# Causal attention layer followed by a Mamba-style layer with gated FFN

A Trainium2 kernel in raw Bass, and a series of changes to it. Each change is traced through the code, then its result is given.

The kernel runs a loop of NB iterations on every engine. In each one it normalises `x`, runs NH attention heads plus a second linear branch, normalises again, runs NPAIR pairs of state-space heads behind a short convolution, and ends with a gated feed-forward block in FT blocks. PE writes eight PSUM banks. Scalar and Vector copy them out and apply the functions, Pool computes `rstd`, `steps`, `x_w` and `sumsq`, and SP issues the resident loads. Heads and pairs alternate between two buffers chosen by `par`. All order across engines comes from counting semaphores that are never reset, so the thresholds that follow the loop are functions of `b`, and the `*_CREDITS` lists give some of them a starting count that stands for a buffer free at the start.

## The inputs

The reference program's inputs, by name, type and shape:

~~~text
L0_attn_x: float32 [4, 512, 256]
L0_attn_W_K: float32 [16, 128, 256]
L0_attn_W_Q: float32 [16, 128, 256]
L0_attn_W_V: float32 [16, 128, 256]
L0_attn_W_O: float32 [256, 2048]
L0_ffn_weight: float32 [256, 256]
L0_ffn_bias: float32 [256]
L1_attn_in_proj_w: float32 [256, 8512]
L1_attn_conv_w: float32 [4352, 4]
L1_attn_conv_b: float32 [4352]
L1_attn_dt_bias: float32 [64]
L1_attn_A_log: float32 [64]
L1_attn_D_param: float32 [64]
L1_attn_norm_w: float32 [4096]
L1_attn_out_proj_w: float32 [4096, 256]
L1_ffn_gate_w: float32 [704, 256]
L1_ffn_up_w: float32 [704, 256]
L1_ffn_down_w: float32 [256, 704]
L1_ffn_gate_s: float32 [704]
L1_ffn_up_s: float32 [704]
L1_ffn_down_s: float32 [256]
~~~

## The kernel

This version passes the check below. Parts that the changes do not touch are left out, as marked.

~~~python
from contextlib import ExitStack
import concourse.bass as bass
from concourse import mybir
F32 = mybir.dt.float32
BF16 = mybir.dt.bfloat16
ALU = mybir.AluOpType
ACT = mybir.ActivationFunctionType
AX_X = mybir.AxisListType.X
P = 128
EPS = 1e-5
TAPS = 4
def two_layers(nc, x, wqkv, wo_t, w0, b0, w_pair, w_out, w_bc, w_dt, conv_par, dt_bias, a_log,
               d_col, norm_col, gate_t, up_t, down_t, gate_s, up_s, down_s, out):
    NB, S, D = x.shape
    NH = wqkv.shape[0]
    NT = S // P
    KT = D // P
    NPAIR = w_pair.shape[0]
    MH = dt_bias.shape[0]
    HD = P // 2
    F = gate_t.shape[2]
    FT = -(-F // P)
    FR = F - (FT - 1) * P
    SCALE = float(P) ** -0.5
    W = NT * P
    assert W == 512 and D == 256 and NH % 2 == 0 and NPAIR % 2 == 0 and NT == 4
    P_AT = {3: 0, 2: 512, 0: 896, 1: 1024}
    PT_AT = {0: 0, 1: 512, 3: 896, 2: 1024}
    NP = 1280
    FEEDS = [(a, c) for a in range(NT) for c in range(a + 1, NT)]
    with ExitStack() as ctx:
        def sb(name, shape, dt=F32):
            return ctx.enter_context(nc.sbuf_tensor(name, shape, dt))
        def sem(name):
            return ctx.enter_context(nc.semaphore(name))
        bank = [ctx.enter_context(nc.psum_tensor(f"bank{i}", [P, 512], F32)) for i in range(8)]
# ... lines 37 to 58 left out
        uw_sb = sb("uw_sb", [P, KT, F])
        dw_sb = sb("dw_sb", [P, FT, D])
        gs_sb = sb("gs_sb", [P, FT])
        us_sb = sb("us_sb", [P, FT])
        ds_bc = sb("ds_bc", [P, D])
        x_sb = sb("x_sb", [P, NT, D])
# ... lines 65 to 81 left out
        x_w = shared[:, 2 * n_mix:2 * n_mix + n_xw].rearrange("p (f q) -> p f q", f=len(FEEDS))
        f_hid = shared[:, 2 * n_mix + n_xw:2 * n_mix + n_xw + FT * W].rearrange("p (f w) -> p f w", f=FT)
        x2 = sb("x2", [P, NT, D])
        place = sb("place", [P, 6 * W + 3 * NP])
# ... lines 86 to 117 left out
        y_out = sb("y_out", [P, NT, D])
        s_loads = sem("loads")
        s_consts = sem("consts")
        s_x_in = sem("x_in")
        s_wh_in0 = sem("wh_in0")
# ... lines 123 to 143 left out
        s_v_ev = sem("v_ev")
        s_scores_done = sem("scores_done")
        s_max_done = sem("max_done")
        s_bias_done = sem("bias_done")
# ... lines 148 to 156 left out
        s_z_done = sem("z_done")
        s_z_ev = sem("z_ev")
        s_attn_out = sem("attn_out")
        s_x2_done = sem("x2_done")
# ... lines 161 to 172 left out
        s_conv_tanh = sem("conv_tanh")
        s_conv_silu = sem("conv_silu")
        s_b_turned = sem("b_turned")
        s_b_ev = sem("b_ev")
# ... lines 177 to 213 left out
        s_ffn_silu = sem("ffn_silu")
        s_ffn_hid = sem("ffn_hid")
        s_ffn_out = sem("ffn_out")
        s_res_ready = sem("res_ready")
        s_y_done = sem("y_done")
        wh_in, wp_in = (s_wh_in0, s_wh_in1), (s_wp_in0, s_wp_in1)
        PE_CREDITS = ((s_z_done, 1), (s_state_done, 1), (s_off_done, 1), (s_projected, 2), (s_ss_done, 1),
                      (s_v_done, 2), (s_xc_done, 2), (s_grow_done, 2))
        ACT_CREDITS = ((s_v_ev, 1), (s_exp_done, 1), (s_pt_a, 1), (s_state_ev, 1), (s_grow_ev, 1))
        DVE_CREDITS = ((s_k_ev, 1), (s_pt_b, 1), (s_z_ev, 1), (s_x2_done, 1), (s_gate_ready, 1), (s_conv_silu, 1),
                       (s_off_scaled, 1), (s_y_ready, 1), (s_hid_ready, 1), (s_ffn_hid, 1), (s_y_done, 1))
        POOL_CREDITS = ((s_squared, 2), (s_stored, 16))
        block = ctx.enter_context(nc.Block())
        N_LOADS = 18
        NCONST = 9
        @block.sync
        def _(sp):
            resident = [
# ... lines 232 to 235 left out
                (d_sb[:], d_col), (norm_sb[:], norm_col), (gw_sb[:], gate_t), (uw_sb[:], up_t),
                (dw_sb[:, 0:FT - 1, :], down_t[0:(FT - 1) * P, :].rearrange("(f p) d -> p f d", p=P)),
                (dw_sb[0:FR, FT - 1, :], down_t[(FT - 1) * P:F, :]),
                (gs_sb[:], gate_s), (us_sb[:], up_s),
                (ds_bc[:], down_s.unsqueeze(0).to_broadcast([P, D])),
            ]
            assert len(resident) == N_LOADS
            for dst, src in resident:
                sp.dma_start(dst, src).then_inc(s_loads, 16)
            with sp.Fori(0, NB) as b:
                sp.wait_ge(s_x2_done, b + 1)
# ... lines 247 to 261 left out
        def _(pool):
            for free, n in POOL_CREDITS:
                pool.sem_inc(free, n)
            pool.memset(ident[:], 0.0).then_inc(s_consts, 1)
            pool.memset(upto[:], 1.0).then_inc(s_consts, 1)
            pool.memset(after[:], 1.0).then_inc(s_consts, 1)
            pool.memset(ones[:], 1.0).then_inc(s_consts, 1)
            pool.memset(causal_bf[:], 0.0).then_inc(s_consts, 1)
            pool.memset(minus_half[:], -0.5).then_inc(s_consts, 1)
            pool.memset(ident_bf[:], 0.0).then_inc(s_consts, 1)
            pool.memset(y_in[:, 0:P], 0.0).then_inc(s_consts, 1)
            pool.wait_ge(s_consts, 8)
            for t in (ident, ident_bf):
                pool.affine_select(out=t[:], in_=t[:], compare_op=ALU.not_equal, fill=1.0, base=0,
# ... lines 276 to 280 left out
            pool.affine_select(out=causal_bf[:], in_=causal_bf[:], compare_op=ALU.is_ge, fill=-1e10, base=0,
                               pattern=[[-1, P]], channel_multiplier=1).then_inc(s_consts, 1)
            def rstd_of(k):
                pool.wait_ge(s_ln_var, k + 1)
                pool.tensor_tensor(rstd[:], var_eps[:], minus_half[:], ALU.pow).then_inc(s_ln_rstd, 1)
            def build_steps(b, n, par):
                N = b * NPAIR + n
                pool.wait_ge(s_grow_done, N + 1)
                for h in range(2):
                    col = da[:, :, bass.ds(n * 2 + h, 1)].to_broadcast([P, NT, P])
                    ins = pool.tensor_tensor(steps[:, par, h, :, :], upto[:].unsqueeze(1).to_broadcast([P, NT, P]), col, ALU.mult)
                ins.then_inc(s_steps_ready, 1)
            def weigh_x(b, n, par):
                N = b * NPAIR + n
                pool.wait_ge(s_xdt_ready, N + 1)
                pool.wait_ge(s_state_done, N + 1)
                at = 0
                for a in range(NT - 1):
                    k = NT - 1 - a
                    o = x_w[:, at:at + k, :].rearrange("p k (h q) -> p k h q", h=2)
                    i0 = x_dt[:, par, a, :].rearrange("p (h q) -> p h q", h=2).unsqueeze(1).to_broadcast([P, k, 2, HD])
                    i1 = dec[:, at:at + k, bass.ds(n * 2, 2)].unsqueeze(3).to_broadcast([P, k, 2, HD])
                    ins = pool.tensor_tensor(o, i0, i1, ALU.mult)
                    at += k
                ins.then_inc(s_xw_ready, 1)
            def add_squares(b, n, par):
                N = b * NPAIR + n
                pool.wait_ge(s_hid_ready, N + 2)
                pool.wait_ge(s_summed, N + b + 1)
                pool.tensor_tensor(square[:], hid[:, par, :], hid[:, par, :], ALU.mult).then_inc(s_squared, 1)
                pool.wait_ge(s_squared, N + 3)
                pool.tensor_tensor(sumsq[:], sumsq[:], square[:], ALU.add).then_inc(s_summed, 1)
            with pool.Fori(0, NB) as b:
                rstd_of(b * 2)
                pool.wait_ge(s_ln_xn, b * 2 + 1)
                pool.wait_ge(s_loads, 16 * N_LOADS)
                pool.tensor_tensor(x_sb[:], x_sb[:], b0_bc[:].unsqueeze(1).to_broadcast([P, NT, D]), ALU.add).then_inc(s_x_bias, 1)
                pool.wait_ge(s_ss_done, b + 1)
                rstd_of(b * 2 + 1)
                pool.memset(sumsq[:], 0.0).then_inc(s_summed, 1)
                pool.wait_ge(s_da_ready, b + 1)
                build_steps(b, 0, 0)
                pool.wait_ge(s_consts, NCONST)
                pool.wait_ge(s_dec_ready, b + 1)
                def pair(n, par, more):
                    if more:
                        build_steps(b, n + 1, 1 - par)
                    weigh_x(b, n, par)
                    add_squares(b, n, par)
                with pool.Fori(0, NPAIR // 2 - 1) as i:
                    for par in range(2):
                        pair(i * 2 + par, par, True)
                pair(NPAIR - 2, 0, True)
                pair(NPAIR - 1, 1, False)
                pool.wait_ge(s_ms_ready, b + 1)
                pool.tensor_tensor(rms[:], ms_eps[:], minus_half[:], ALU.pow).then_inc(s_rms_ready, 1)
        @block.tensor
        def _(pe):
            for free, n in PE_CREDITS:
                pe.sem_inc(free, n)
            mm = pe.matmul
            pe.wait_ge(s_consts, NCONST)
            pe.wait_ge(s_setup_dve, 3)
            for o in range(KT):
# ... lines 345 to 348 left out
            def turn_norm(k):
                pe.wait_ge(s_ln_xn, k + 1)
                for d in range(KT):
                    for t in range(NT):
                        ins = pe.transpose(bank[d][:, t * P:(t + 1) * P], xn[:, t, d * P:(d + 1) * P], ident[:])
                ins.then_inc(s_ln_turned, 1)
                pe.wait_ge(s_ln_xnt, k + 1)
                pe.wait_ge(s_xnt_half, k + 1)
            def project_qk(b, h, par):
                N = b * NH + h
                pe.wait_ge(wh_in[par], (N - par + 2) * 8)
                pe.wait_ge(s_v_ev, N + 1)
                for k in range(KT):
                    ins = mm(bank[0][:], lhsT=wh[:, par, 0, k, :], rhs=xn_t[:, k, :], start=(k == 0), stop=(k == KT - 1))
                ins.then_inc(s_q_done, 1)
                pe.wait_ge(s_k_ev, N + 1)
                for k in range(KT):
                    ins = mm(bank[1][:], lhsT=wh[:, par, 1, k, :], rhs=xn_t[:, k, :], start=(k == 0), stop=(k == KT - 1))
                ins.then_inc(s_k_done, 1)
            def project_v(b, h, par):
                N = b * NH + h
                pe.wait_ge(s_q_ev, N + 1)
                for t in range(NT):
                    for k in range(KT):
                        ins = mm(bank[0][:, t * P:(t + 1) * P], lhsT=xn_t[:, k, t * P:(t + 1) * P],
                                 rhs=wh[:, par, 2, k, :], start=(k == 0), stop=(k == KT - 1))
                ins.then_inc(s_v_done, 1)
            def score(b, h, par):
                N = b * NH + h
                pe.wait_ge(s_k_ev, N + 2)
                pe.wait_ge(s_exp_done, N + 1)
                for q, bk, at in ((3, 2, 0), (2, 3, 0), (0, 3, 384), (1, 4, 0)):
                    w = (q + 1) * P
                    mm(bank[bk][:, at:at + w], lhsT=q_t[:, par, q * P:(q + 1) * P], rhs=k_t[:, par, 0:w], start=True, stop=True)
                    mm(bank[bk][:, at + w - P:at + w], lhsT=ident_bf[:], rhs=causal_bf[:], start=False, stop=True,
                       skip_group_check=True).then_inc(s_scores_done, 1)
            def turn_probs(b, h, par):
                N = b * NH + h
                pe.wait_ge(s_norm_done, N + 1)
                pe.wait_ge(s_pt_a, N + 1)
                for q in range(NT):
                    ins = pe.transpose(bank[5][:, q * P:(q + 1) * P], prob[:, par, P_AT[q]:P_AT[q] + P], ident[:])
                ins.then_inc(s_turned_a, 1)
                pe.wait_ge(s_pt_b, N + 1)
                for k, q in ((1, 1), (1, 2), (1, 3), (3, 3)):
                    at = PT_AT[k] - PT_AT[1] + (q - k) * P
                    ins = pe.transpose(bank[6][:, at:at + P], prob[:, par, P_AT[q] + k * P:P_AT[q] + (k + 1) * P], ident[:])
                ins.then_inc(s_turned_b, 1)
                pe.wait_ge(s_z_ev, N + 1)
                for q in (2, 3):
                    ins = pe.transpose(bank[7][:, (q - 2) * P:(q - 1) * P], prob[:, par, P_AT[q] + 2 * P:P_AT[q] + 3 * P], ident[:])
                ins.then_inc(s_turned_c, 1)
            def weigh_values(b, h, par):
                N = b * NH + h
                pe.wait_ge(s_pt_a, N + 2)
                pe.wait_ge(s_pt_b, N + 2)
                pe.wait_ge(s_pt_c, N + 1)
                pe.wait_ge(s_v_ev, N + 2)
                for k in range(NT):
                    ins = mm(bank[7][:, k * P:W], lhsT=v_sb[:, par, k, :], rhs=prob_t[:, PT_AT[k]:PT_AT[k] + W - k * P],
                             start=(k == 0), stop=True, skip_group_check=True)
                ins.then_inc(s_z_done, 1)
            def out_tile(banks, t):
                return bank[banks[t // 2]][:, (t % 2) * D:(t % 2 + 1) * D]
            def attention_out(b):
                pe.wait_ge(s_z_ev, (b + 1) * NH + 1)
                for t in range(NT):
                    for h in range(NH):
                        mm(out_tile((0, 1), t), lhsT=z_t[:, h, t * P:(t + 1) * P], rhs=wo_sb[:, h, :],
                           start=(h == 0), stop=False)
                    for k in range(KT):
                        ins = mm(out_tile((0, 1), t), lhsT=xn_t[:, k, t * P:(t + 1) * P], rhs=w0_t[:, k, :],
                                 start=False, stop=(k == KT - 1))
                ins.then_inc(s_attn_out, 1)
            def mamba_start(b):
                for i in range(2):
                    for k in range(KT):
                        ins = mm(bank[i][:], lhsT=wbc_sb[:, k, i * P:(i + 1) * P], rhs=xn_t[:, k, :], start=(k == 0), stop=(k == KT - 1))
                    ins.then_inc(s_bc_done, 1)
                for t in range(NT):
                    for k in range(KT):
                        ins = mm(bank[2][:, t * MH:(t + 1) * MH], lhsT=xn_t[:, k, t * P:(t + 1) * P], rhs=wdt_sb[:, k, :],
                                 start=(k == 0), stop=(k == KT - 1))
                ins.then_inc(s_dt_done, 1)
                pe.wait_ge(s_da_ready, b + 1)
                for i, (a, c) in enumerate(FEEDS):
                    o = bank[5][:, i * MH:(i + 1) * MH]
                    ins = mm(o, lhsT=after[:], rhs=da[:, a, :], start=True, stop=(c == a + 1))
                    for m in range(a + 1, c):
                        ins = mm(o, lhsT=ones[:], rhs=da[:, m, :], start=False, stop=(m == c - 1))
                ins.then_inc(s_dec_done, 1)
                pe.wait_ge(s_conv_silu, b * (NPAIR + 2) + 3)
                for t in range(NT):
                    ins = pe.transpose(bank[4][:, t * P:(t + 1) * P], b_t[:, t * P:(t + 1) * P], ident[:])
                ins.then_inc(s_b_turned, 1)
                for t in range(NT):
                    ins = mm(bank[3][:, t * P:(t + 1) * P], lhsT=b_t[:, t * P:(t + 1) * P], rhs=c_t[:, t * P:(t + 1) * P],
                             start=True, stop=True)
                ins.then_inc(s_cb_done, 1)
            def project_pair(b, n, par):
                N = b * NPAIR + n
                pe.wait_ge(wp_in[par], (N - par + 2) * 8)
                pe.wait_ge(s_gate_ready, N + 1)
                for k in range(KT):
                    ins = mm(bank[0][:], lhsT=wp[:, par, 0, k, :], rhs=xn_t[:, k, :], start=(k == 0), stop=(k == KT - 1))
                ins.then_inc(s_gate_done, 1)
                pe.wait_ge(s_taps_done, N + b * 2 + 2)
                for k in range(KT):
                    ins = mm(bank[1][:], lhsT=wp[:, par, 1, k, :], rhs=xn_t[:, k, :], start=(k == 0), stop=(k == KT - 1))
                ins.then_inc(s_xc_done, 1)
            def segments(b, n, par):
                N = b * NPAIR + n
                pe.wait_ge(s_steps_ready, N + 1)
                pe.wait_ge(s_grow_ev, N + 1)
                mm(bank[3][:], lhsT=after[:], rhs=steps[:, par, 0, :, :].rearrange("p c i -> p (c i)"), start=True, stop=True).then_inc(s_seg0_done, 1)
                pe.wait_ge(s_off_scaled, N + 1)
                mm(bank[4][:], lhsT=after[:], rhs=steps[:, par, 1, :, :].rearrange("p c i -> p (c i)"), start=True, stop=True).then_inc(s_seg1_done, 1)
            def turn_x(b, n, par):
                N = b * NPAIR + n
                pe.wait_ge(s_conv_silu, N + b * 2 + 4)
                pe.wait_ge(s_state_ev, N + 1)
                for t in range(NT):
                    ins = pe.transpose(bank[2][:, t * P:(t + 1) * P], xs[:, par, t * P:(t + 1) * P], ident[:])
                ins.then_inc(s_x_turned, 1)
            def make_states(b, n, par):
                N = b * NPAIR + n
                pe.wait_ge(s_xw_ready, N + 1)
                for c in range(1, NT):
                    into = [i for i, f in enumerate(FEEDS) if f[1] == c]
                    for i in into:
                        ins = mm(bank[2][:, (c - 1) * P:c * P], lhsT=b_sb[:, FEEDS[i][0], :], rhs=x_w[:, i, :],
                                 start=(i == into[0]), stop=(i == into[-1]))
                ins.then_inc(s_state_done, 1)
            def grown(b, n, par):
                N = b * NPAIR + n
                pe.wait_ge(s_mix_exp0, N + 1)
                for h in range(2):
                    ins = mm(bank[3][h * HD:(h + 1) * HD, 0:W - P], lhsT=ones[:, 0:HD],
                             rhs=steps[:, par, h, 1:NT, :].rearrange("p c i -> p (c i)"), start=True, stop=True)
                ins.then_inc(s_grow_done, 1)
            def off_block(b, n, par):
                N = b * NPAIR + n
                pe.wait_ge(s_mix_exp1, N + 1)
                pe.wait_ge(s_state_ev, N + 2)
                for c in range(1, NT):
                    ins = mm(bank[4][:, (c - 1) * P:c * P], lhsT=state[:, c - 1, :], rhs=c_t[:, c * P:(c + 1) * P], start=True, stop=True)
                ins.then_inc(s_off_done, 1)
            def in_block(b, n, par):
                N = b * NPAIR + n
                pe.wait_ge(s_mix_ready, N + 1)
                pe.wait_ge(s_xdt_ready, N + 1)
                pe.wait_ge(s_y_ready, N + 1)
                for c in range(NT):
                    for h in range(2):
                        ins = mm(bank[5][h * HD:(h + 1) * HD, c * P:(c + 1) * P], lhsT=x_dt[:, par, c, h * HD:(h + 1) * HD],
                                 rhs=mix[:, par, h, c * P:(c + 1) * P], start=True, stop=True)
                ins.then_inc(s_diag_done, 1)
            def project_out(b, n, par, first, last):
                N = b * NPAIR + n
                pe.wait_ge(s_hid_ready, N + 2)
                for t in range(NT):
                    ins = mm(out_tile((6, 7), t), lhsT=hid[:, par, t * P:(t + 1) * P],
                             rhs=wout_sb[:, n if isinstance(n, int) else bass.ds(n, 1), :],
                             start=(first and t % 2 == 0), stop=last, skip_group_check=True)
                ins.then_inc(s_projected, 1)
            def ffn(b):
                for f in range(FT):
                    m = P if f < FT - 1 else FR
                    o = (f % 2) * 2
                    N = b * FT + f
                    if f >= 2:
                        pe.wait_ge(s_ffn_hid, N)
                    for k in range(KT):
                        ins = mm(bank[o][0:m, :], lhsT=gw_sb[:, k, f * P:f * P + m], rhs=xn_t[:, k, :], start=(k == 0), stop=(k == KT - 1))
                    ins.then_inc(s_ffn_gate, 1)
                    for k in range(KT):
                        ins = mm(bank[o + 1][0:m, :], lhsT=uw_sb[:, k, f * P:f * P + m], rhs=xn_t[:, k, :], start=(k == 0), stop=(k == KT - 1))
                    ins.then_inc(s_ffn_up, 1)
            def ffn_down(b):
                pe.wait_ge(s_ffn_hid, (b + 1) * FT + 1)
                for t in range(NT):
                    for f in range(FT):
                        m = P if f < FT - 1 else FR
                        ins = mm(out_tile((4, 5), t), lhsT=f_hid[0:m, f, t * P:(t + 1) * P], rhs=dw_sb[0:m, f, :],
                                 start=(f == 0), stop=(f == FT - 1))
                ins.then_inc(s_ffn_out, 1)
            with pe.Fori(0, NB) as b:
                pe.wait_ge(s_y_done, b + 1)
                turn_norm(b * 2)
                project_qk(b, 0, 0)
                project_v(b, 0, 0)
                score(b, 0, 0)
                def head(h, par, more):
                    if more:
                        project_qk(b, h + 1, 1 - par)
                    turn_probs(b, h, par)
                    if more:
                        project_v(b, h + 1, 1 - par)
                        score(b, h + 1, 1 - par)
                    weigh_values(b, h, par)
                with pe.Fori(0, NH // 2 - 1) as i:
                    for par in range(2):
                        head(i * 2 + par, par, True)
                head(NH - 2, 0, True)
                head(NH - 1, 1, False)
# ... lines 554 to 560 left out
                def pair(n, par, more, first=False, last=False):
                    segments(b, n, par)
                    turn_x(b, n, par)
                    if more:
                        project_pair(b, n + 1, 1 - par)
                    make_states(b, n, par)
                    grown(b, n, par)
                    off_block(b, n, par)
                    in_block(b, n, par)
                    if not first:
                        project_out(b, n - 1, 1 - par, False, False)
                def first_out():
                    project_out(b, 0, 0, True, False)
                pair(0, 0, True, first=True)
                segments(b, 1, 1)
                turn_x(b, 1, 1)
                project_pair(b, 2, 0)
                make_states(b, 1, 1)
                grown(b, 1, 1)
                off_block(b, 1, 1)
                in_block(b, 1, 1)
                first_out()
                with pe.Fori(1, NPAIR // 2 - 1) as i:
                    for par in range(2):
                        pair(i * 2 + par, par, True)
                pair(NPAIR - 2, 0, True)
                pair(NPAIR - 1, 1, False)
                project_out(b, NPAIR - 1, 1, False, True)
                pe.wait_ge(s_summed, (b + 1) * (NPAIR + 1))
                for t in range(NT):
                    ins = mm(bank[4][:, t:t + 1], lhsT=sumsq[:, t * P:(t + 1) * P], rhs=ones[:, 0:1], start=True, stop=True)
                ins.then_inc(s_ss_done, 1)
                ffn(b)
                pe.wait_ge(s_ms_ready, b + 1)
                ffn_down(b)
        @block.scalar
        def _(act):
            for free, n in ACT_CREDITS:
                act.sem_inc(free, n)
            A = act.activation
            act.wait_ge(s_loads, 16 * N_LOADS)
            A(exp_a[:], exp_a[:], ACT.Exp).then_inc(s_setup_act, 1)
            def copy_out(dst, src, done):
                A(dst, src, ACT.Copy).then_inc(done, 1)
            def q_out(b, h, par):
                act.wait_ge(s_q_done, b * NH + h + 1)
                copy_out(q_t[:, par, :], bank[0][:], s_q_ev)
            def v_out(b, h, par):
                act.wait_ge(s_v_done, b * NH + h + 3)
                copy_out(v_sb[:, par, :, :].rearrange("p t d -> p (t d)"), bank[0][:], s_v_ev)
            def exps(b, h, par):
                N = b * NH + h
                act.wait_ge(s_bias_done, N + 1)
                for q, bk, at in ((3, 2, 0), (2, 3, 0), (0, 3, 384), (1, 4, 0)):
                    w = (q + 1) * P
                    ins = A(prob[:, par, P_AT[q]:P_AT[q] + w], bank[bk][:, at:at + w], ACT.Exp,
                            bias=bias[:, par, q:q + 1], scale=SCALE, accum_out=total[:, par, q:q + 1])
                ins.then_inc(s_exp_done, 1)
            def probs_out(b, h, par):
                N = b * NH + h
                act.wait_ge(s_turned_a, N + 1)
                act.wait_ge(s_z_done, N + 1)
                copy_out(prob_t[:, 0:512], bank[5][:], s_pt_a)
                act.wait_ge(s_turned_c, N + 1)
                copy_out(prob_t[:, 1024:NP], bank[7][:, 0:256], s_pt_c)
            def gate_tanh(b, n, par):
                N = b * NPAIR + n
                act.wait_ge(s_gate_done, N + 1)
                act.wait_ge(s_gate_ready, N + 1)
                A(gate_th[:], bank[0][:], ACT.Tanh, scale=0.5).then_inc(s_gate_tanh, 1)
            def tap_now(k, ch, src):
                act.wait_ge(s_conv_silu, k + 1)
                A(conv_acc[:], src, ACT.Identity, bias=conv_sb[:, ch, TAPS:TAPS + 1],
                  scale=conv_sb[:, ch, TAPS - 1:TAPS]).then_inc(s_tap0, 1)
            def conv_tanh(k):
                act.wait_ge(s_taps_done, k + 1)
                A(conv_th[:], conv_acc[:], ACT.Tanh).then_inc(s_conv_tanh, 1)
            def pair_conv_start(b, n):
                act.wait_ge(s_xc_done, b * NPAIR + n + 3)
                tap_now(b * (NPAIR + 2) + 2 + n, n if isinstance(n, int) else bass.ds(n, 1), bank[1][:])
            act.wait_ge(s_setup_dve, 5)
            with act.Fori(0, NB) as b:
# ... lines 643 to 647 left out
                def head(h, par, more):
                    if more:
                        q_out(b, h + 1, 1 - par)
                    probs_out(b, h, par)
                    if more:
                        v_out(b, h + 1, 1 - par)
                        exps(b, h + 1, 1 - par)
# ... lines 655 to 661 left out
                K = b * (NPAIR + 2)
# ... lines 663 to 679 left out
                def pair(n, par, more):
                    N = b * NPAIR + n
# ... lines 682 to 692 left out
                    act.wait_ge(s_off_scaled, N + 1)
                    A(grow[:, 0:W - P], bank[3][:, 0:W - P], ACT.Exp).then_inc(s_grow_ev, 1)
                    if more:
                        conv_tanh(K + n + 3)
                with act.Fori(0, NPAIR // 2 - 1) as i:
                    for par in range(2):
                        pair(i * 2 + par, par, True)
                pair(NPAIR - 2, 0, True)
                pair(NPAIR - 1, 1, False)
                for f in range(FT):
                    m = P if f < FT - 1 else FR
                    o = (f % 2) * 2
                    N = b * FT + f
                    act.wait_ge(s_ffn_gate, N + 1)
                    if f >= 2:
                        act.wait_ge(s_ffn_hid, N)
                    A(f_half[0:m, f % 2, :], bank[o][0:m, :], ACT.Copy, scale=gs_sb[0:m, f:f + 1]).then_inc(s_ffn_scaled, 1)
                    A(f_th[0:m, f % 2, :], bank[o][0:m, :], ACT.Tanh, scale=gs_sb[0:m, f:f + 1]).then_inc(s_ffn_tanh, 1)
        @block.vector
        def _(dve):
            for free, n in DVE_CREDITS:
                dve.sem_inc(free, n)
            stt = dve.scalar_tensor_tensor
            tt = dve.tensor_tensor
            ts = dve.tensor_scalar
            dve.wait_ge(s_loads, 16 * N_LOADS)
            dve.tensor_reduce(w0_abs[:], w0_sb[:], AX_X, ALU.add, apply_absolute_value=True).then_inc(s_setup_dve, 1)
            ts(w0_sign[:], w0_sb[:], 0.0, 2.0, ALU.is_ge, ALU.mult).then_inc(s_setup_dve, 1)
            dve.wait_ge(s_setup_dve, 2)
            ts(w0_sign[:], w0_sign[:], -1.0, 1.0 / D, ALU.add, ALU.mult).then_inc(s_setup_sign, 1)
            dve.wait_ge(s_setup_sign, 1)
            for o in range(KT):
                ins = stt(out=w0_t[:, o, :], in0=w0_sign[:, o, :], scalar=w0_abs[:, o:o + 1], in1=w0_sb[:, o, :], op0=ALU.mult, op1=ALU.subtract)
            ins.then_inc(s_setup_sign, 1)
            dve.wait_ge(s_setup_sign, 2)
            tt(w0_sb[:], w0_t[:], w0_sb[:], ALU.add).then_inc(s_setup_dve, 1)
            dve.wait_ge(s_setup_pe, 1)
            dve.tensor_copy(w0_t[:].rearrange("p k d -> p (k d)"), bank[0][:]).then_inc(s_setup_dve, 1)
            ts(conv_sb[:], conv_sb[:], 0.5, None, ALU.mult)
            ts(gs_sb[:], gs_sb[:], 0.5, None, ALU.mult)
            tt(wout_sb[:], wout_sb[:], norm_sb[:].unsqueeze(2).to_broadcast([P, NPAIR, D]), ALU.mult)
            tt(dw_sb[:, 0:FT - 1, :], dw_sb[:, 0:FT - 1, :], ds_bc[:].unsqueeze(1).to_broadcast([P, FT - 1, D]), ALU.mult)
            tt(dw_sb[0:FR, FT - 1, :], dw_sb[0:FR, FT - 1, :], ds_bc[0:FR, :], ALU.mult).then_inc(s_setup_dve, 1)
            dve.wait_ge(s_setup_dve, 5)
            def layernorm(k, src):
                for t in range(NT):
                    ins = dve.bn_stats(stats[:, t, :], src[:, t, :])
                ins.then_inc(s_ln_stats, 1)
                dve.wait_ge(s_ln_stats, k * 2 + 1)
                dve.memset(spacer[:], 0.0)
                for t in range(NT):
                    ins = dve.bn_aggr(meanvar[:, t, :], stats[:, t, :])
                ins.then_inc(s_ln_stats, 1)
                dve.wait_ge(s_ln_stats, k * 2 + 2)
                ts(var_eps[:], meanvar[:, :, 1:2].rearrange("p t o -> p (t o)"), EPS, None, ALU.add).then_inc(s_ln_var, 1)
                dve.wait_ge(s_ln_rstd, k + 1)
                for t in range(NT):
                    ins = ts(xn[:, t, :], src[:, t, :], meanvar[:, t, 0:1], rstd[:, t:t + 1], ALU.subtract, ALU.mult)
                ins.then_inc(s_ln_xn, 1)
                dve.wait_ge(s_ln_turned, k + 1)
                dve.tensor_copy(xn_t[:, 1, :], bank[1][:]).then_inc(s_ln_xnt, 1)
            def k_out(b, h, par):
                dve.wait_ge(s_k_done, b * NH + h + 1)
                dve.wait_ge(s_q_ev, b * NH + h + 1)
                dve.tensor_copy(k_t[:, par, :], bank[1][:]).then_inc(s_k_ev, 1)
            def maxima(b, h, par):
                N = b * NH + h
                for j, (q, bk, at) in enumerate(((3, 2, 0), (2, 3, 0), (0, 3, 384), (1, 4, 0))):
                    w = (q + 1) * P
                    dve.wait_ge(s_scores_done, N * NT + (j + 1 if bk != 3 else 3))
                    ins = dve.tensor_reduce(neg_max[:, par, q:q + 1], bank[bk][:, at:at + w], AX_X, ALU.max, negate=True)
                ins.then_inc(s_max_done, 1)
                dve.wait_ge(s_max_done, N + 1)
                ts(bias[:, par, :], neg_max[:, par, :], SCALE, None, ALU.mult).then_inc(s_bias_done, 1)
            def normalise(b, h, par):
                N = b * NH + h
                dve.wait_ge(s_exp_done, N + 2)
                dve.reciprocal(inv_total[:, par, :], total[:, par, :]).then_inc(s_inv_done, 1)
                dve.wait_ge(s_inv_done, N + 1)
                for q in range(NT):
                    pr = prob[:, par, P_AT[q]:P_AT[q] + (q + 1) * P]
                    ins = ts(pr, pr, inv_total[:, par, q:q + 1], None, ALU.mult)
                ins.then_inc(s_norm_done, 1)
            def pair_gate(b, n, par):
                N = b * NPAIR + n
                dve.wait_ge(s_gate_tanh, N + 1)
                stt(out=gate[:, par, :], in0=gate_th[:], scalar=1.0, in1=bank[0][:], op0=ALU.add, op1=ALU.mult).then_inc(s_gate_ready, 1)
            def conv_taps(k, ch, src):
                dve.wait_ge(s_tap0, k + 1)
                for back, done in ((1, s_tap1), (2, s_tap2), (3, s_taps_done)):
                    if back > 1:
                        dve.wait_ge((s_tap1, s_tap2)[back - 2], k + 1)
                    stt(out=conv_acc[:, back:W], in0=src[:, 0:W - back], scalar=conv_sb[:, ch, TAPS - 1 - back:TAPS - back],
                        in1=conv_acc[:, back:W], op0=ALU.mult, op1=ALU.add).then_inc(done, 1)
            def conv_end(k, dst):
                dve.wait_ge(s_conv_tanh, k + 1)
                stt(out=dst, in0=conv_th[:], scalar=1.0, in1=conv_acc[:], op0=ALU.add, op1=ALU.mult).then_inc(s_conv_silu, 1)
            def wide(t):
                return t[:].rearrange("p t h -> p (t h)")
            with dve.Fori(0, NB) as b:
# ... lines 793 to 797 left out
                def head(h, par, more):
                    N = b * NH + h
# ... lines 800 to 806 left out
                    dve.wait_ge(s_z_done, N + 2)
                    dst = z_t[:, h, :] if isinstance(h, int) else z_t[:, bass.ds(h, 1), :].rearrange("p h w -> p (h w)")
                    dve.tensor_copy(dst, bank[7][:]).then_inc(s_z_ev, 1)
                    if more:
                        normalise(b, h + 1, 1 - par)
# ... lines 812 to 824 left out
                K = b * (NPAIR + 2)
# ... lines 826 to 845 left out
                def pair(n, par, more):
                    N = b * NPAIR + n
# ... lines 848 to 856 left out
                    if more:
                        pair_gate(b, n + 1, 1 - par)
                        conv_taps(K + n + 3, n + 1 if isinstance(n, int) else bass.ds(n + 1, 1), bank[1])
                    dve.wait_ge(s_off_done, N + 2)
                    dve.wait_ge(s_grow_ev, N + 2)
# ... lines 862 to 864 left out
                    dve.wait_ge(s_off_scaled, N + 2)
                    stt(out=y_x[:], in0=xs[:, par, :], scalar=d_sb[:, n:n + 1] if isinstance(n, int) else d_sb[:, bass.ds(n, 1)],
                        in1=y_in[:], op0=ALU.mult, op1=ALU.add).then_inc(s_skip_done, 1)
                    dve.wait_ge(s_diag_done, N + 1)
# ... lines 869 to 881 left out
                for f in range(FT):
                    m = P if f < FT - 1 else FR
                    o = (f % 2) * 2
                    N = b * FT + f
                    dve.wait_ge(s_ffn_tanh, N + 1)
                    dve.wait_ge(s_ffn_hid, N + 1)
                    stt(out=f_silu[0:m, :], in0=f_th[0:m, f % 2, :], scalar=1.0, in1=f_half[0:m, f % 2, :], op0=ALU.add, op1=ALU.mult).then_inc(s_ffn_silu, 1)
                    dve.wait_ge(s_ffn_silu, N + 1)
                    dve.wait_ge(s_ffn_up, N + 1)
                    stt(out=f_hid[0:m, f, :], in0=bank[o + 1][0:m, :], scalar=us_sb[0:m, f:f + 1], in1=f_silu[0:m, :], op0=ALU.mult, op1=ALU.mult).then_inc(s_ffn_hid, 1)
                dve.wait_ge(s_ffn_out, b + 1)
                for i in range(2):
# ... lines 894 to 904 left out
def kernel(**inputs):
# ... lines 906 to 909 left out
    def tiles(w_t):
        return w_t.reshape(-1, P, w_t.shape[1]).transpose(1, 0, 2)
    NH, DH, D = a["L0_attn_W_Q"].shape
# ... lines 913 to 920 left out
    F = a["L1_ffn_gate_w"].shape[0]
    ft = -(-F // P)
    def column(v):
        c = np.zeros((ft * P,), v.dtype)
        c[:F] = v
        return c.reshape(ft, P).T
# ... lines 927 to 951 left out
    for name, v in arrays.items():
        v = np.ascontiguousarray(v)
        fed[f"in_{name}"] = v
        aps[name] = nc.dram_tensor(f"in_{name}", v.shape, mybir.dt.from_np(v.dtype), kind="ExternalInput").ap()
    aps["out"] = nc.dram_tensor("out_0", arrays["x"].shape, F32, kind="ExternalOutput").ap()
# ... lines 957 to 959 left out
~~~

## The check

Each version is built for the chip and then run in the instruction-level simulator with its race detector on. The run must end, and the outputs must be finite and agree with the reference within bounds. A version can fail by a data race (a PSUM bank conflict among them), a semaphore race, a deadlock, NaN or inf, wrong values, a read of memory that it has not written, or a refusal by the build. The simulator fills memory that was never written with NaN and refuses most reads of bytes that still belong to an earlier tile.

## Change 1, to the kernel above

~~~diff
--- before.py
+++ after.py
@@ -313,10 +313,11 @@
             with pool.Fori(0, NB) as b:
                 rstd_of(b * 2)
                 pool.wait_ge(s_ln_xn, b * 2 + 1)
-                pool.wait_ge(s_loads, 16 * N_LOADS)
+                pool.wait_ge(s_loads, 16 * (N_LOADS))
                 pool.tensor_tensor(x_sb[:], x_sb[:], b0_bc[:].unsqueeze(1).to_broadcast([P, NT, D]), ALU.add).then_inc(s_x_bias, 1)
+                rstd_of(b * 2 + 1)
+                pool.wait_ge(s_consts, NCONST)
                 pool.wait_ge(s_ss_done, b + 1)
-                rstd_of(b * 2 + 1)
                 pool.memset(sumsq[:], 0.0).then_inc(s_summed, 1)
                 pool.wait_ge(s_da_ready, b + 1)
                 build_steps(b, 0, 0)
~~~

The change moves Pool's second `rstd_of` call ahead of the `s_ss_done` wait, adds an `s_consts` wait between them, and puts parentheses around `N_LOADS`. Two things are to be checked: whether `rstd` and `var_eps` stay ordered against Vector by `s_ln_var` and `s_ln_rstd` alone, and whether the `memset` of `sumsq` still follows the matmuls that read it in the previous iteration.

`rstd_of(b * 2 + 1)` waits for `s_ln_var` at 2b + 2, the increment on Vector's second write of `var_eps` in the iteration. Vector then stops at `dve.wait_ge(s_ln_rstd, k + 1)`, so `var_eps` cannot change until Pool's `pow` has completed. The earlier readers of `rstd` are the four `ts` into `xn` for k = 2b. `layernorm` leaves that call only behind `s_ln_turned`, raised by PE after `s_ln_xn`, so those reads precede the new write. `s_ss_done` takes no part in this.

`pool.memset(sumsq[:], 0.0)` still stands directly behind `pool.wait_ge(s_ss_done, b + 1)`. With a credit of 1, that count means b sets of matmuls on `sumsq`, all those of earlier iterations. PE issues them after `s_summed` reaches b(NPAIR + 1), which Pool's finished iterations supplied, so the wait needs nothing from iteration b.

The moved call only hands `s_ln_rstd` over earlier, behind `s_x_bias`. The added wait asks for 9 on `s_consts`: eight memsets and the `affine_select` on `causal_bf`, all issued before the loop.

Verdict: it passes the check.

Result: the version passed the check.

## Change 2, on top of change 1

This one passes the check and is taken as given; later changes start from it.

~~~diff
--- before.py
+++ after.py
@@ -599,7 +599,7 @@
             for free, n in ACT_CREDITS:
                 act.sem_inc(free, n)
             A = act.activation
-            act.wait_ge(s_loads, 16 * N_LOADS)
+            act.wait_ge(s_loads, 16 * (N_LOADS))
             A(exp_a[:], exp_a[:], ACT.Exp).then_inc(s_setup_act, 1)
             def copy_out(dst, src, done):
                 A(dst, src, ACT.Copy).then_inc(done, 1)
@@ -716,7 +716,7 @@
             stt = dve.scalar_tensor_tensor
             tt = dve.tensor_tensor
             ts = dve.tensor_scalar
-            dve.wait_ge(s_loads, 16 * N_LOADS)
+            dve.wait_ge(s_loads, 16 * (N_LOADS))
             dve.tensor_reduce(w0_abs[:], w0_sb[:], AX_X, ALU.add, apply_absolute_value=True).then_inc(s_setup_dve, 1)
             ts(w0_sign[:], w0_sb[:], 0.0, 2.0, ALU.is_ge, ALU.mult).then_inc(s_setup_dve, 1)
             dve.wait_ge(s_setup_dve, 2)
@@ -760,7 +760,7 @@
                 N = b * NH + h
                 for j, (q, bk, at) in enumerate(((3, 2, 0), (2, 3, 0), (0, 3, 384), (1, 4, 0))):
                     w = (q + 1) * P
-                    dve.wait_ge(s_scores_done, N * NT + (j + 1 if bk != 3 else 3))
+                    dve.wait_ge(s_scores_done, (N) * NT + (j + 1 if bk != 3 else 3))
                     ins = dve.tensor_reduce(neg_max[:, par, q:q + 1], bank[bk][:, at:at + w], AX_X, ALU.max, negate=True)
                 ins.then_inc(s_max_done, 1)
                 dve.wait_ge(s_max_done, N + 1)
~~~

## Change 3, on top of change 2

~~~diff
--- before.py
+++ after.py
@@ -313,11 +313,10 @@
             with pool.Fori(0, NB) as b:
                 rstd_of(b * 2)
                 pool.wait_ge(s_ln_xn, b * 2 + 1)
-                pool.wait_ge(s_loads, 16 * (N_LOADS))
+                pool.wait_ge(s_loads, 16 * N_LOADS)
                 pool.tensor_tensor(x_sb[:], x_sb[:], b0_bc[:].unsqueeze(1).to_broadcast([P, NT, D]), ALU.add).then_inc(s_x_bias, 1)
+                pool.wait_ge(s_ss_done, b + 1)
                 rstd_of(b * 2 + 1)
-                pool.wait_ge(s_consts, NCONST)
-                pool.wait_ge(s_ss_done, b + 1)
                 pool.memset(sumsq[:], 0.0).then_inc(s_summed, 1)
                 pool.wait_ge(s_da_ready, b + 1)
                 build_steps(b, 0, 0)
~~~

The change puts Pool's `s_ss_done` wait back ahead of the second `rstd_of`, removes the `s_consts` wait between them, and drops the parentheses around `N_LOADS`. Two things are to be checked: whether `s_ss_done` can reach `b + 1` without needing the `rstd` of that same iteration, and whether `build_steps` reads a finished `upto` without the removed `s_consts` wait.

`PE_CREDITS` starts `s_ss_done` at 1, and PE adds one per iteration at the matmuls on `sumsq`. So `b + 1` asks for the matmuls of iterations 0 to b - 1: none at b = 0, and otherwise a set that PE issues before `ffn(b - 1)`. Its own condition, `s_summed` at b(NPAIR + 1), is met by one memset and NPAIR adds in each earlier Pool iteration. No `rstd` of iteration b enters, so Pool passes on to `rstd_of(b * 2 + 1)`, and `s_x_bias` has already been issued ahead of the wait.

`upto` is written in Pool's setup, before the `affine_select` that carries the ninth `s_consts` increment. Per the Trainium skill's GPSIMD Engine Reference, that instruction completes when all eight cores are done, and each core works in order, so a count of 9 covers `upto`.

PE waits for that 9 before any transpose. Vector's first `layernorm` ends behind PE's `s_ln_turned`, so its second `s_ln_var` increment follows. Pool needs that increment in `rstd_of(1)`, which precedes `build_steps`. The chain supplies the order without the removed line.

Verdict: it passes the check.

Result: the version passed the check.

## Change 4, on top of change 2

~~~diff
--- before.py
+++ after.py
@@ -412,7 +412,7 @@
             def out_tile(banks, t):
                 return bank[banks[t // 2]][:, (t % 2) * D:(t % 2 + 1) * D]
             def attention_out(b):
-                pe.wait_ge(s_z_ev, (b + 1) * NH + 1)
+                pe.wait_ge(s_z_ev, (b + 2) * NH)
                 for t in range(NT):
                     for h in range(NH):
                         mm(out_tile((0, 1), t), lhsT=z_t[:, h, t * P:(t + 1) * P], rhs=wo_sb[:, h, :],
~~~

The change replaces the threshold of the `s_z_ev` wait at the head of `attention_out`, from `(b + 1) * NH + 1` to `(b + 2) * NH`. Two things are to be checked: whether the new count covers the copies of every head into `z_t` before the matmuls read it, and whether `s_z_ev`, with its starting credit, can reach that count before `attention_out` of the same iteration issues.

Vector raises `s_z_ev` on each `dve.tensor_copy(dst, bank[7][:])`, the copy of one head into `z_t`, so there are NH increments per iteration over a credit of 1. When all heads of iteration b are copied the count is (b + 1)·NH + 1. The new threshold (b + 2)·NH is not below that, so every copy the matmuls read would be covered.

Reaching it is another matter. The difference is NH - 1, and `assert` demands `NH % 2 == 0`, so it is at least 1. At b = 0 PE waits for 2·NH while the heads of iteration 0 bring the count to NH + 1.

Every further increment belongs to a head of iteration 1 or later. The first has N = NH, and its copy stands behind `dve.wait_ge(s_z_done, N + 2)`, that is NH + 2. `s_z_done` has a credit of 1 and one increment per `weigh_values`, so iteration 0 leaves it at NH + 1. The missing one is a `weigh_values` of iteration 1, which PE issues only after `attention_out(0)`, where it is parked. PE needs Vector's copy, and that copy needs PE's matmuls.

Verdict: it deadlocks.

Result: the version deadlocked.

~~~text
DeadlockException: Deadlock detected!
simulate(): machine quiescent with 42 timeline(s) still parked — deadlock:
  core 0 I-1398: parked on SemWait { wait: SyncWait { sync_type: semaphore, id: 117, ant_name: Some("ln_turned"), wait_mode: sem_ge_reg, wait_value: None, wait_reg: Some("Activation_tmp_1395") }, receive_overhead_ns: 8 }
  core 0 I-1890: parked on SemWait { wait: SyncWait { sync_type: semaphore, id: 140, ant_name: Some("attn_out"), wait_mode: sem_ge_reg, wait_value: None, wait_reg: Some("DVE_tmp_1668") }, receive_overhead_ns: 11 }
  core 0 I-193: parked on SemWait { wait: SyncWait { sync_type: semaphore, id: 114, ant_name: Some("ln_var"), wait_mode: sem_ge_reg, wait_value: None, wait_reg: Some("Pool_tmp_190") }, receive_overhead_ns: 35 }
[cut]
~~~
